# Grouped-query causal attention plus routed and shared experts over normalised tokens

A Trainium2 kernel in raw Bass, and a series of changes to it. Each change is traced through the code, then its result is given.

The kernel adds causal attention, a shared expert and top-2 routed experts to `y`, which holds 8 blocks of 128 tokens. Eight key heads run in turn, each over two batches and four query blocks; DVE's `slot(g, b, i, ...)` handles one block, and the 31 expert tiles are interleaved with key heads 1 to 7. TensorE writes scores, transposes and products into eight PSUM banks, DVE takes row maxima and subtracts low parts, ScalarE takes exponentials and high parts, Pool splits weights, normalises probabilities and issues the indirect DMAs, and the sync engine loads and stores. Products use a high and a low part of each operand. Ordering between engines is by hand-counted semaphores; `count` derives many of their targets from key head, batch and step.

## The inputs

The reference program's inputs, by name, type and shape:

~~~text
L0_attn_x: float32 [2, 512, 512]
L0_attn_Wq: float32 [4096, 512]
L0_attn_Wk: float32 [1024, 512]
L0_attn_Wv: float32 [1024, 512]
L0_attn_Wo: float32 [512, 4096]
L0_ffn_router_w: float32 [512, 16]
L0_ffn_router_b: float32 [16]
L0_ffn_router_bias: float32 [16]
L0_ffn_ew1: float32 [16, 512, 128]
L0_ffn_eb1: float32 [16, 128]
L0_ffn_ew2: float32 [16, 512, 128]
L0_ffn_eb2: float32 [16, 128]
L0_ffn_ew3: float32 [16, 128, 512]
L0_ffn_eb3: float32 [16, 512]
L0_ffn_sw1: float32 [512, 256]
L0_ffn_sb1: float32 [256]
L0_ffn_sw2: float32 [512, 256]
L0_ffn_sb2: float32 [256]
L0_ffn_sw3: float32 [256, 512]
L0_ffn_sb3: float32 [512]
~~~

## The kernel

This version passes the check below. Parts that the changes do not touch are left out, as marked.

~~~python
from contextlib import ExitStack
import numpy as np
import concourse.bass as bass
from concourse import mybir
F32 = mybir.dt.float32
F32R = mybir.dt.float32r
BF16 = mybir.dt.bfloat16
I32 = mybir.dt.int32
ALU = mybir.AluOpType
ACT = mybir.ActivationFunctionType
AX_X = mybir.AxisListType.X
P = 128
B, T, D = 2, 512, 512
TB = T // P
NB = B * TB
HC = D // P
HEADS, KV = 32, 8
G = HEADS // KV
E, GROUPS, TOPG, TOPK = 16, 4, 2, 2
EG = E // GROUPS
TILES = 31
PER_HEAD = 5
XROWS = TILES * P
EPS = 1e-5
BIG = 3.0e38
MASKED = -1.0e38
TR_BANKS, ROUTE_BANK = (5, 6, 0, 1), 7
LT_BANKS = (3, 4)
UP_BANKS, LIN_BANKS, DOWN_BANKS = (0, 1), (2, 3), (4, 5, 6, 7)
S_BANKS, MOE_BANK, PROJ_BANK, OUT_BANK, PT_BANKS, OT_BANK = (0, 1), 2, 3, 4, (5, 6), 7
FIRST_Q_BANKS, FIRST_KV_BANKS, FIRST_KT_BANK = (0, 1, 4, 5), (2, 3), 6
LAST_OUT_BANK = 3
SHARE = [((0, 1), (2, 3)), ((0, 1), (2, 3)), ((0,), (1,), (2,), (3,)), ((0,), (1,), (2,), (3,))]
HALVES = [((0,), (1,)), ((0,), (1,)), ((0, 1), (2, 3)), ((0, 1), (2, 3))]
USES = 12
USE0 = [0, 2, 4, 8]
TRS = 10
TR0 = [0, 1, 3, 6]
KV_ORDER, Q_ORDER = 2, (3, 4, 5, 6)
PROB_WIDTH = (3 * P, 4 * P)
ZERO_PARTS = ((0, 8), (8, 16), (16, 24), (24, 31))
def wait_count(eng, sem, value):
    if not isinstance(value, int) or value > 0:
        eng.wait_ge(sem, value)
def count(per_step, g, b, k):
    return (2 * per_step) * g + (per_step * b + k)
def block_before(g, b, i, n=1):
    i -= n
    return (g, b, i) if i >= 0 else (g, 0, i + TB) if b else (g - 1, 1, i + TB)
def tile_of(g, m):
    return PER_HEAD * g + (m - PER_HEAD)
def build(nc, x, wq, wkv, wo, shared, sb3, w12, w3, b12, b3, router_w, router_b, router_bias,
          q_cos, q_sin, k_rot, out):
    x_slots = nc.dram_tensor("x_slots", (XROWS, D), F32).ap()
    y_slots = nc.dram_tensor("y_slots", (XROWS, D), F32).ap()
# ... lines 56 to 59 left out
    with ExitStack() as ctx:
        def sb(name, shape, dt=F32, stack=ctx):
            return stack.enter_context(nc.sbuf_tensor(name, shape, dt))
        def sem(name):
            return ctx.enter_context(nc.semaphore(name))
        y = sb("y", [P, NB, D])
        xT_hi = sb("xT_hi", [P, HC, B * T], F32R)
        xT_lo = sb("xT_lo", [P, HC, B * T], F32R)
        ident = sb("ident", [P, P])
        qc = sb("qc", [P, T])
        qs = sb("qs", [P, T])
        kr = sb("kr", [P, TB, 3, 64])
        causal = sb("causal", [P, TB * P])
        slots = sb("slots", [P, 2 * NB], I32)
        slot_gate = sb("slot_gate", [P, 2 * NB])
        tile_expert = sb("tile_expert", [P, 32], I32)
        bank = [ctx.enter_context(nc.psum_tensor(f"bank{i}", [P, 512], F32)) for i in range(8)]
        with ExitStack() as raws:
            w12_raw = sb("w12_raw", [P, HC, 2 * P], stack=raws)
            w3_raw = sb("w3_raw", [P, D], stack=raws)
        with ExitStack() as routing:
            xn = sb("xn", [P, NB, D], stack=routing)
# ... lines 82 to 184 left out
        kT_psum, kT_hi_ok, kT_split = sem("kT_psum"), sem("kT_hi_ok"), sem("kT_split")
        s_psum, max_ok, exps_ok, rsum_ok, prob_ok = (sem(n) for n in ("s_psum", "max_ok", "exps_ok", "rsum_ok", "prob_ok"))
        pT_psum, pT_hi_ok, pT_split, pv_done = (sem(n) for n in ("pT_psum", "pT_hi_ok", "pT_split", "pv_done"))
        oT_hi_ok, oT_split, o_psum, o_added = (sem(n) for n in ("oT_hi_ok", "oT_split", "o_psum", "o_added"))
        xg_in, w12_in, w3_in, eb12_in, b3_in = (sem(n) for n in ("xg_in", "w12_in", "w3_in", "eb12_in", "b3_in"))
        w12_hi_ok, w12_split, w3_hi_ok, w3_split = (sem(n) for n in ("w12_hi_ok", "w12_split", "w3_hi_ok", "w3_split"))
        xgT_psum, xgT_hi_ok, xgT_split = (sem(n) for n in ("xgT_psum", "xgT_hi_ok", "xgT_split"))
        eup_psum, act_in_ok, lin_ok, eexp_ok, esig_ok = (sem(n) for n in ("eup_psum", "act_in_ok", "lin_ok", "eexp_ok", "esig_ok"))
        einv_ok, eh_ok, hT_psum, hT_hi_ok, hT_split = (sem(n) for n in ("einv_ok", "eh_ok", "hT_psum", "hT_hi_ok", "hT_split"))
        edown_psum, moe_y_ok, y_stored = sem("edown_psum"), sem("moe_y_ok"), sem("y_stored")
        gath_in = [sem(f"gath_in{s}") for s in range(8)]
        combined = sem("combined")
        stored = sem("stored")
        pool_free, dve_free = sem("pool_free"), sem("dve_free")
        block = ctx.enter_context(nc.Block())
        @block.sync
        def _(sp):
            for n in range(NB):
                sp.dma_start(y[:, n, :], xt[n]).then_inc(x_in[n], 16)
            sp.dma_start(rw[:, :, :], router_w.rearrange("(c p) e -> p c e", p=P)).then_inc(small_in, 16)
            sp.dma_start(rb[:, 0, :], router_b.partition_broadcast(P)).then_inc(small_in, 16)
            sp.dma_start(rb[:, 1, :], router_bias.partition_broadcast(P)).then_inc(small_in, 16)
            for s in range(2):
# ... lines 208 to 214 left out
            sp.dma_start(kr[:, :, :, :], k_rot).then_inc(tables_in, 16)
            sp.wait_ge(zeros_ok, 1)
            for n0, n1 in ZERO_PARTS:
                sp.dma_start(x_slots[P * n0:P * n1, :].rearrange("(p n) (m d) -> p (n m) d", p=P, m=2),
                             zeros[:, :].unsqueeze(1).broadcast_to([P, 2 * (n1 - n0), D // 2])).then_inc(zeroed, 16)
            def row(t, n):
                return t[bass.ds(n, 1), :, :].rearrange("a p n -> (a p) n")
            def load_wq(g, h):
                sp.wait_ge(q_psum, count(4, g, 1, h + 1))
                sp.dma_start(wq_raw[:, h, :], row(wq, G * g + (G + h))).then_inc(wq_in[h], 16)
            def load_wkv(g):
                sp.wait_ge(kv_psum, count(2, g, 1, 2))
                sp.dma_start(wkv_raw[:, :, :, :].rearrange("p c k o -> p (c k o)"),
                             wkv[bass.ds(g + 1, 1), :, :, :, :].rearrange("a p c k o -> (a p) (c k o)")).then_inc(wkv_in, 16)
# ... lines 229 to 234 left out
            def load_x(k):
                wait_count(sp, xgT_psum, k)
                sp.dma_start(xg[:, :], xs_tiles[bass.ds(k, 1), :, :].rearrange("a p d -> (a p) d")).then_inc(xg_in, 16)
                return sp.value_load(tile_expert[0:1, bass.ds(k, 1)], min_val=0, max_val=E - 1)
            def load_w12(k, e):
                wait_count(sp, eup_psum, k)
                sp.dma_start(w12_raw[:, :, :].rearrange("p c n -> p (c n)"), row(w12, e)).then_inc(w12_in, 16)
            def load_b12(k, e):
                wait_count(sp, act_in_ok, k)
                sp.dma_start(eb12[:, :, :].rearrange("p m n -> p (m n)"),
                             b12[bass.ds(e, 1), :].partition_broadcast(P).rearrange("p a n -> p (a n)")).then_inc(eb12_in, 16)
            def load_w3(k, e):
                wait_count(sp, edown_psum, k)
                sp.dma_start(w3_raw[:, :], row(w3, e)).then_inc(w3_in, 16)
            def store_y(k):
                sp.wait_ge(moe_y_ok, k + 1)
                sp.dma_start(ys_tiles[bass.ds(k, 1), :, :].rearrange("a p d -> (a p) d"), moe_y[:, :])\
                  .then_inc(y_stored, 16)
            def load_b3(k, e):
                wait_count(sp, y_stored, 16 * k)
                sp.dma_start(moe_y[:, :], b3[bass.ds(e, 1), :].partition_broadcast(P)
                             .rearrange("p a n -> p (a n)")).then_inc(b3_in, 16)
# ... lines 257 to 309 left out
            load_b3(0, e)
            with sp.Fori(1, KV - 1) as g:
                key_head(g)
            for c in range(G):
                load_wo(KV - 1, c)
            store_y(TILES - 1)
            for n in range(NB):
                sp.wait_ge(o_added, 8 * (KV - 1) + n + 1)
                sp.wait_ge(combined, 2 * n + 2)
                sp.dma_start(ot[n], y[:, n, :]).then_inc(stored, 16)
            sp.wait_ge(stored, 16 * NB)
        @block.gpsimd
        def _(pool):
            nc.gpsimd.memset(ident[:, :], 0.0).then_inc(consts, 1)
            nc.gpsimd.memset(causal[:, :], 0.0).then_inc(consts, 1)
            nc.gpsimd.memset(before[:, :, :], 1.0).then_inc(consts, 1)
            nc.gpsimd.memset(earlier[:, :], 1.0).then_inc(consts, 1)
            nc.gpsimd.memset(ones16[:, :], 1.0).then_inc(consts, 1)
            pool.wait_ge(consts, 5)
            nc.gpsimd.affine_select(out=ident[:, :], in_=ident[:, :], compare_op=ALU.not_equal, fill=1.0, base=0,
                                    pattern=[[-1, P]], channel_multiplier=1).then_inc(consts, 1)
            diagonal = causal[:, (TB - 1) * P:TB * P]
            nc.gpsimd.affine_select(out=diagonal, in_=diagonal, compare_op=ALU.is_ge, fill=MASKED, base=0,
                                    pattern=[[-1, P]], channel_multiplier=1).then_inc(consts, 1)
            nc.gpsimd.affine_select(out=before[:, :, :], in_=before[:, :, :], compare_op=ALU.is_gt, fill=0.0, base=0,
                                    pattern=[[1, E], [-1, E]], channel_multiplier=0).then_inc(consts, 1)
            nc.gpsimd.affine_select(out=earlier[:, :], in_=earlier[:, :], compare_op=ALU.is_gt, fill=0.0, base=0,
                                    pattern=[[1, P]], channel_multiplier=-1).then_inc(consts, 1)
            def split(hi, lo, src, hi_ok, lo_ok, n):
                nc.gpsimd.tensor_scalar(hi, src, 1.0, 1.0, ALU.mult, ALU.mult).then_inc(hi_ok, 1)
                pool.wait_ge(hi_ok, n)
                nc.gpsimd.tensor_tensor(lo, src, hi.bitcast(F32), ALU.subtract).then_inc(lo_ok, 1)
            nc.gpsimd.memset(zeros[:, :], 0.0).then_inc(zeros_ok, 1)
            for s in range(2):
                pool.wait_ge(eraw_in[s], 16)
                for m in range(2):
                    split(ew_hi[:, s, m, :], ew_lo[:, s, m, :], eraw[:, s, m * D:(m + 1) * D],
                          ew_hi_ok, ew_split, 2 * s + m + 1)
            pool.wait_ge(out_bias_in, 16)
            for n in range(NB):
                pool.wait_ge(xn_ready, n + 1)
                nc.gpsimd.tensor_tensor(y[:, n, :], y[:, n, :], out_bias[:, :], ALU.add).then_inc(y_biased, 1)
            for s in range(2):
                split(ew_hi[:, s, 2, :], ew_lo[:, s, 2, :], eraw[:, s, 2 * D:3 * D], ew_hi_ok, ew_split, 5 + s)
            def add_q(g, b, h):
                pool.wait_ge(q_turned, count(4, g, b, h + 1))
                wait_count(pool, q_split, count(4, g, b, h))
                nc.gpsimd.tensor_tensor(rot[:, 0, :], rot[:, 0, :], rot[:, 1, :], ALU.add).then_inc(q_summed, 1)
            def add_k(g, b, i):
                pool.wait_ge(k_turned, count(2, g, b, i + 1))
                nc.gpsimd.tensor_tensor(ksum[:, 2 * i:2 * i + 2, :], krot[:, 0], krot[:, 1], ALU.add)\
                    .then_inc(k_summed, 1)
            def split_q(g, h):
                pool.wait_ge(wq_in[h], 16 * g + 16)
                pool.sem_inc(pool_free, 1)
                split(wq_hi[:, h, :], wq_lo[:, h, :], wq_raw[:, h, :], w_hi_ok, w_split, 6 * g + Q_ORDER[h])
            def split_kv(g):
                pool.wait_ge(wkv_in, 16 * g + 16)
                pool.sem_inc(pool_free, 1)
                for k in range(2):
                    part = slice(2 * k, 2 * k + 2)
                    split(wkv_hi[:, part], wkv_lo[:, part], wkv_raw[:, part], w_hi_ok, w_split, 6 * g + (k + 1))
            def split_w12(k):
                pool.wait_ge(w12_in, 16 * k + 16)
                pool.sem_inc(pool_free, 1)
                for n in range(2):
                    part = slice(2 * n, 2 * n + 2)
                    split(w12_hi[:, part], w12_lo[:, part], w12_raw[:, part], w12_hi_ok, w12_split, 2 * k + (n + 1))
            def split_w3(k):
                pool.wait_ge(w3_in, 16 * k + 16)
                pool.sem_inc(pool_free, 1)
                split(w3_hi[:, :], w3_lo[:, :], w3_raw[:, :], w3_hi_ok, w3_split, k + 1)
            def normalise(g, b, i):
                pool.wait_ge(rsum_ok, count(4, g, b, i + 1))
                pool.sem_inc(pool_free, 1)
                for h in range(G):
                    row = prob[i % 2][:, h, 0:P * (i + 1)]
                    last = nc.gpsimd.tensor_scalar(row, row, rsum[:, G * i + h:G * i + h + 1], 1.0, ALU.mult, ALU.mult)
                last.then_inc(prob_ok, 1)
            def scatter(n):
                pool.wait_ge(slots_ok, 1)
                pool.wait_ge(zeroed, 16 * len(ZERO_PARTS))
                for j in range(2):
                    nc.gpsimd.indirect_dma_start(
                        out=x_slots, out_offset=bass.IndirectOffsetOnAxis(ap=slots[:, j * NB + n:j * NB + n + 1], axis=0),
                        in_=xn[:, n, :], in_offset=None, bounds_check=XROWS - 1).then_inc(scattered[n], 16)
            def gather(n, j):
                s = 2 * (n % TB) + j
                if n == 0 and j == 0:
                    pool.wait_ge(y_stored, 16 * TILES)
                if n >= TB:
                    pool.wait_ge(combined, 2 * (n - TB) + j + 1)
                nc.gpsimd.indirect_dma_start(
                    out=gath[:, s, :], out_offset=None, in_=y_slots,
                    in_offset=bass.IndirectOffsetOnAxis(ap=slots[:, j * NB + n:j * NB + n + 1], axis=0),
# ... lines 405 to 409 left out
            add_k(0, 0, 1)
            def step(g, b, more, tiles, place_x=False, collect=False):
                ng, nb = (g, 1) if b == 0 else (g + 1, 0)
                feeds = more or b == 0
# ... lines 414 to 467 left out
        def _(act):
# ... lines 469 to 483 left out
            for t in range(4):
# ... lines 485 to 487 left out
                nc.scalar.activation(act_out[:, t % 2, :], bank[UP_BANKS[t % 2]][:, :], ACT.Silu,
                                     bias=eraw[:, s, 3 * D:3 * D + 1]).then_inc(silu_ok, 1)
                act.wait_ge(h_ok, t + 1)
                nc.scalar.activation(h_hi[:, s, b, :], hid[:, t % 2, :], ACT.Copy).then_inc(h_hi_ok, 1)
            def hi_q(g, b, h, turned=rot):
                act.wait_ge(q_summed, count(4, g, b, h + 1))
                nc.scalar.activation(q_hi[:, b, h, :], turned[:, 0, :], ACT.Copy).then_inc(q_hi_ok, 1)
            def hi_v(g, b, i, at=PROJ_BANK):
                act.wait_ge(k_turned, count(2, g, b, i + 1))
# ... lines 497 to 500 left out
            def hi_kT(g, b, at=PROJ_BANK):
                act.wait_ge(kT_psum, count(1, g, b, 1))
                nc.scalar.activation(kT_hi[:, b, :], bank[at][:, :], ACT.Copy).then_inc(kT_hi_ok, 1)
            def exps(g, b, i, m):
                use = USE0[i] + m
                act.wait_ge(max_ok, count(USES, g, b, use + 1))
                for k, h in enumerate(SHARE[i][m]):
                    col = slice(G * i + h, G * i + h + 1)
                    last = nc.scalar.activation(prob[i % 2][:, h, 0:P * (i + 1)],
                                                bank[S_BANKS[use % 2]][:, 256 * k:256 * k + P * (i + 1)], ACT.Exp,
                                                bias=nmax[:, col], scale=-1.0, accum_out=psum_row[:, col])
                last.then_inc(exps_ok, 1)
            def hi_oT(pg, pb, pi):
                act.wait_ge(pv_done, count(TRS, pg, pb, TR0[pi] + pi + 1))
                wait_count(act, o_psum, count(4 * G, pg, pb, G * (pi - 1)))
                nc.scalar.activation(oT_hi[:, pi % 2], bank[OT_BANK].rearrange("p (h t) -> p h t", h=G), ACT.Copy)\
                    .then_inc(oT_hi_ok, 1)
            def hi_pT(g, b, n):
                act.wait_ge(pT_psum, count(TRS, g, b, n + 1))
                wait_count(act, pv_done, count(TRS, g, b, n - 1))
                nc.scalar.activation(pT_hi[:, n % 2, :], bank[PT_BANKS[n % 2]][:, :], ACT.Copy).then_inc(pT_hi_ok, 1)
# ... lines 522 to 528 left out
            def hi_wo(g, c):
                act.wait_ge(wo_in[c], 16 * g + 16)
                nc.scalar.activation(wo_hi[:, c, :], wo_raw[:, c, :], ACT.Copy).then_inc(wo_hi_ok, 1)
# ... lines 532 to 536 left out
            def expert_sigmoid(k):
                act.wait_ge(act_in_ok, k + 1)
                wait_count(act, eh_ok, k)
                nc.scalar.activation(sig[:, :], act_in[:, 0, :], ACT.Exp, scale=-1.0).then_inc(eexp_ok, 1)
                act.wait_ge(eexp_ok, k + 1)
                nc.scalar.activation(sig[:, :], sig[:, :], ACT.Copy, bias=1.0).then_inc(esig_ok, 1)
            def hi_hT(k):
                act.wait_ge(hT_psum, k + 1)
                wait_count(act, edown_psum, k)
                nc.scalar.activation(hT_hi[:, :], bank[MOE_BANK][:, 2 * P:3 * P], ACT.Copy).then_inc(hT_hi_ok, 1)
            def moe(g, b, i, point, tiles):
                at = (b, i, point)
                if tiles:
                    if at == (0, 0, "late"):
                        hi_xg(tile_of(g, 0))
                    if at == (0, 1, "mid"):
                        expert_sigmoid(tile_of(g, 0))
                    if at == (0, 1, "late"):
                        hi_hT(tile_of(g, 0))
                if tiles == PER_HEAD:
                    if at == (0, 2, "mid"):
                        hi_xg(tile_of(g, 1))
                    if at == (0, 2, "end"):
                        expert_sigmoid(tile_of(g, 1))
                    if at == (0, 3, "start"):
                        hi_hT(tile_of(g, 1))
                    if at == (0, 3, "late"):
                        hi_xg(tile_of(g, 2))
                    if at == (1, 0, "mid"):
                        expert_sigmoid(tile_of(g, 2))
                    if at == (1, 0, "late"):
                        hi_hT(tile_of(g, 2))
                    if at == (1, 1, "mid"):
                        hi_xg(tile_of(g, 3))
                    if at == (1, 1, "end"):
                        expert_sigmoid(tile_of(g, 3))
                    if at == (1, 2, "mid"):
                        hi_hT(tile_of(g, 3))
                    if at == (1, 3, "start"):
                        hi_xg(tile_of(g, 4))
                    if at == (1, 3, "mid"):
                        expert_sigmoid(tile_of(g, 4))
                    if at == (1, 3, "late"):
                        hi_hT(tile_of(g, 4))
            def slot(g, b, i, more, begun, tiles):
# ... lines 582 to 633 left out
                if begun:
                    hi_oT(*last)
            def key_head(g, more, tiles, first=False):
                for n in range(B * TB):
                    slot(g, n // TB, n % TB, more, n > 0 or not first, tiles)
# ... lines 639 to 646 left out
        def _(dve):
            done = [0]
            def link(ins):
                done[0] += 1
                ins.then_inc(chain, 1)
                dve.wait_ge(chain, done[0])
# ... lines 653 to 659 left out
            var, std, inv, tmp = (lnt[:, k, :] for k in range(4))
            nc.vector.tensor_scalar(var, mv[:, :, 1], EPS, None, ALU.add).then_inc(var_ready, 1)
            dve.wait_ge(std_ready, 1)
            link(nc.vector.reciprocal(inv, std))
# ... lines 664 to 680 left out
            def hidden(t):
# ... lines 682 to 685 left out
                nc.vector.scalar_tensor_tensor(h, bank[LIN_BANKS[t % 2]][:, :], eraw[:, s, 3 * D + 1:3 * D + 2],
                                               act_out[:, t % 2, :], ALU.add, ALU.mult).then_inc(h_ok, 1)
                dve.wait_ge(h_ok, t + 1)
                dve.wait_ge(h_hi_ok, t + 1)
                nc.vector.tensor_tensor(h_lo[:, s, b, :], h, h_hi[:, s, b, :].bitcast(F32), ALU.subtract)\
                    .then_inc(h_split, 1)
            def over_blocks(row):
                return row.unsqueeze(1).broadcast_to([P, NB, E])
            def over_experts(col):
                return col.unsqueeze(2).broadcast_to([P, NB, E])
            dve.wait_ge(logits_ok, 1)
# ... lines 697 to 700 left out
            dve.wait_ge(exp_ok, 1)
            link(nc.vector.tensor_reduce(red[:, 1, :], score, AX_X, ALU.add))
            link(nc.vector.reciprocal(red[:, 2, :], red[:, 1, :]))
            link(nc.vector.tensor_tensor(score, score, over_experts(red[:, 2, :]), ALU.mult))
            link(nc.vector.tensor_tensor(score, score, over_blocks(rb[:, 1, :]), ALU.add))
            def top(result, v, n, k, between=lambda t: None):
                v_i = v.unsqueeze(3).broadcast_to([P, NB, n, n])
                v_j = v.unsqueeze(2).broadcast_to([P, NB, n, n])
                more, same = beat[:, 0, :, 0:n, 0:n], beat[:, 1, :, 0:n, 0:n]
                link(nc.vector.tensor_tensor(more, v_j, v_i, ALU.is_gt))
                link(nc.vector.tensor_tensor(same, v_j, v_i, ALU.is_equal))
                between(1)
                link(nc.vector.tensor_tensor(same, same, before[:, 0:n, 0:n].unsqueeze(1).broadcast_to([P, NB, n, n]),
                                             ALU.mult))
                link(nc.vector.tensor_tensor(more, more, same, ALU.add))
                between(2)
                link(nc.vector.tensor_reduce(result, more, AX_X, ALU.add))
                link(nc.vector.tensor_scalar(result, result, float(k), None, ALU.is_lt))
            dve.wait_ge(consts, 9)
            in_groups = score.rearrange("p n (g e) -> p n g e", g=GROUPS)
            link(nc.vector.tensor_reduce(grp[:, 0], in_groups, AX_X, ALU.max))
            top(grp[:, 1], grp[:, 0], GROUPS, TOPG)
            link(nc.vector.tensor_scalar(grp[:, 2], grp[:, 1], -1.0, BIG, ALU.add, ALU.mult))
            masked_groups = masked.rearrange("p n (g e) -> p n g e", g=GROUPS)
            link(nc.vector.tensor_tensor(masked_groups, in_groups,
                                         grp[:, 1].unsqueeze(3).broadcast_to([P, NB, GROUPS, EG]), ALU.mult))
            link(nc.vector.tensor_tensor(masked_groups, masked_groups,
                                         grp[:, 2].unsqueeze(3).broadcast_to([P, NB, GROUPS, EG]), ALU.add))
            hidden(0)
            top(chosen[:, :, :], masked, E, TOPK, between=hidden)
            nc.vector.tensor_copy(chosen16[:, :, :], chosen[:, :, :]).then_inc(chosen_ok, 1)
            nc.vector.tensor_tensor(gate_of[:, :, :], score, chosen[:, :, :], ALU.mult)
            def add_down(n):
                dve.wait_ge(down_psum, n + 1)
                dve.wait_ge(y_biased, n + 1)
                nc.vector.tensor_tensor(y[:, n, :], y[:, n, :], bank[DOWN_BANKS[n % 4]][:, :], ALU.add)\
                    .then_inc(down_added, 1)
            hidden(3)
            for n in range(NB):
                add_down(n)
            def row_places():
# ... lines 742 to 773 left out
                link(nc.vector.tensor_tensor(spare, gate_of[:, :, :], spare, ALU.subtract))
                nc.vector.tensor_reduce(slot_gate[:, 0:NB], spare, AX_X, ALU.add).then_inc(slots_ok, 1)
            dve.wait_ge(tables_in, 48)
            def turn_q1(g, b, h, at=PROJ_BANK, turned=rot):
# ... lines 778 to 803 left out
                src = bank[at].rearrange("p (n k o) -> p n k o", n=2, k=2)[:, :, 1, :]
                dve.wait_ge(v_hi_ok, count(2, g, b, i + 1))
                nc.vector.tensor_tensor(v_lo[:, b, 2 * i:2 * i + 2, :], src, v_hi[:, b, 2 * i:2 * i + 2, :].bitcast(F32),
                                        ALU.subtract).then_inc(v_split, 1)
            def lo_kT(g, b, at=PROJ_BANK):
                dve.wait_ge(kT_hi_ok, count(1, g, b, 1))
                nc.vector.tensor_tensor(kT_lo[:, b, :], bank[at][:, :], kT_hi[:, b, :].bitcast(F32),
                                        ALU.subtract).then_inc(kT_split, 1)
            def maxima(g, b, i, m):
                use, width = USE0[i] + m, P * (i + 1)
                dve.wait_ge(s_psum, count(USES, g, b, use + 1))
                dve.sem_inc(dve_free, 1)
                for k, h in enumerate(SHARE[i][m]):
                    s = bank[S_BANKS[use % 2]][:, 256 * k:256 * k + width]
                    last = nc.vector.tensor_tensor_reduce(s, s, causal[:, TB * P - width:TB * P], -1.0, -MASKED * 3.0,
                                                          ALU.add, ALU.min, nmax[:, G * i + h:G * i + h + 1])
                last.then_inc(max_ok, 1)
            def inverse_sums(g, b, i):
                dve.wait_ge(exps_ok, count(USES, g, b, USE0[i] + len(SHARE[i])))
                nc.vector.reciprocal(rsum[:, G * i:G * i + G], psum_row[:, G * i:G * i + G]).then_inc(rsum_ok, 1)
            def lo_oT(pg, pb, pi):
                dve.wait_ge(oT_hi_ok, count(4, pg, pb, pi + 1))
                nc.vector.tensor_tensor(oT_lo[:, pi % 2], bank[OT_BANK].rearrange("p (h t) -> p h t", h=G),
                                        oT_hi[:, pi % 2].bitcast(F32), ALU.subtract).then_inc(oT_split, 1)
            def add_out(pg, pb, pi, at=OUT_BANK):
                dve.wait_ge(o_psum, count(4 * G, pg, pb, G * (pi + 1)))
                n = TB * pb + pi
                nc.vector.tensor_tensor(y[:, n, :], y[:, n, :], bank[at][:, :], ALU.add).then_inc(o_added, 1)
            def lo_pT(g, b, n):
                dve.wait_ge(pT_hi_ok, count(TRS, g, b, n + 1))
# ... lines 834 to 839 left out
            for h in range(G):
# ... lines 841 to 847 left out
                dve.wait_ge(q_turned, h + 1)
                nc.vector.tensor_tensor(turned[:, 0, :], turned[:, 0, :], turned[:, 1, :], ALU.add).then_inc(q_summed, 1)
            lo_q(0, 0, TB - 1, first_rot[1])
            def lo_wo(g, c):
                dve.wait_ge(wo_hi_ok, 4 * g + (c + 1))
                nc.vector.tensor_tensor(wo_lo[:, c, :], wo_raw[:, c, :], wo_hi[:, c, :].bitcast(F32),
                                        ALU.subtract).then_inc(wo_split, 1)
# ... lines 855 to 858 left out
            def add_b12(k):
                dve.wait_ge(eup_psum, k + 1)
                dve.wait_ge(eb12_in, 16 * k + 16)
                nc.vector.tensor_tensor(act_in[:, :, :], bank[MOE_BANK][:, 0:2 * P].rearrange("p (m n) -> p m n", m=2),
                                        eb12[:, :, :], ALU.add).then_inc(act_in_ok, 1)
                dve.wait_ge(act_in_ok, k + 1)
                nc.vector.tensor_tensor(act_in[:, 1, :], act_in[:, 0, :], act_in[:, 1, :], ALU.mult).then_inc(lin_ok, 1)
# ... lines 866 to 875 left out
            def add_b3(k):
                dve.wait_ge(edown_psum, k + 1)
                dve.wait_ge(b3_in, 16 * k + 16)
                nc.vector.tensor_tensor(moe_y[:, :], bank[MOE_BANK][:, :], moe_y[:, :], ALU.add).then_inc(moe_y_ok, 1)
            def combine(n, j):
                s = 2 * (n % TB) + j
                dve.wait_ge(gath_in[s], 16 * (n // TB) + 16)
                if j == 1:
                    dve.wait_ge(combined, 2 * n + 1)
                nc.vector.scalar_tensor_tensor(y[:, n, :], gath[:, s, :], slot_gate[:, j * NB + n:j * NB + n + 1],
                                               y[:, n, :], ALU.mult, ALU.add).then_inc(combined, 1)
            def moe(g, b, i, point, tiles):
                at = (b, i, point)
                if tiles:
                    if at == (0, 0, "late"):
                        lo_xg(tile_of(g, 0))
                    if at == (0, 1, "start"):
                        add_b12(tile_of(g, 0))
                    if at == (0, 1, "mid"):
                        expert_hidden(tile_of(g, 0))
                    if at == (0, 1, "late"):
                        lo_hT(tile_of(g, 0))
                    if at == (0, 2, "start"):
                        add_b3(tile_of(g, 0))
                if tiles == PER_HEAD:
                    if at == (0, 2, "mid"):
                        lo_xg(tile_of(g, 1))
                    if at == (0, 2, "late"):
                        add_b12(tile_of(g, 1))
                    if at == (0, 2, "end"):
                        expert_hidden(tile_of(g, 1))
                    if at == (0, 3, "start"):
                        lo_hT(tile_of(g, 1))
                    if at == (0, 3, "mid"):
                        add_b3(tile_of(g, 1))
                    if at == (0, 3, "late"):
                        lo_xg(tile_of(g, 2))
                    if at == (1, 0, "start"):
                        add_b12(tile_of(g, 2))
                    if at == (1, 0, "mid"):
                        expert_hidden(tile_of(g, 2))
                    if at == (1, 0, "late"):
                        lo_hT(tile_of(g, 2))
                    if at == (1, 1, "start"):
                        add_b3(tile_of(g, 2))
                    if at == (1, 1, "mid"):
                        lo_xg(tile_of(g, 3))
                    if at == (1, 1, "late"):
                        add_b12(tile_of(g, 3))
                    if at == (1, 1, "end"):
                        expert_hidden(tile_of(g, 3))
                    if at == (1, 2, "mid"):
                        lo_hT(tile_of(g, 3))
                    if at == (1, 2, "late"):
                        add_b3(tile_of(g, 3))
                    if at == (1, 3, "start"):
                        lo_xg(tile_of(g, 4))
                    if at == (1, 3, "mid"):
                        add_b12(tile_of(g, 4))
                    if at == (1, 3, "past"):
                        expert_hidden(tile_of(g, 4))
                    if at == (1, 3, "late"):
                        lo_hT(tile_of(g, 4))
                    if at == (1, 3, "after"):
                        add_b3(tile_of(g, 4))
                if tiles == 1 and b == 1 and point == "late":
                    dve.wait_ge(o_added, 8 * (KV - 1) + i + 2)
                    for n in (2 * i, 2 * i + 1):
                        combine(n, 0)
                        combine(n, 1)
            def slot(g, b, i, more, begun, begun2, tiles):
                following = (g, 1) if b == 0 else (g + 1, 0)
                feeds = more or b == 0
                last = block_before(g, b, i)
                values = [last[:2] + (TR0[last[2]] + j,) for j in range(last[2] + 1)] if begun else []
                if feeds and i == 1:
# ... lines 952 to 1010 left out
                if feeds and i == 3:
                    turn_q1(*following, 3)
                    turn_q2(*following, 3)
                moe(g, b, i, "end", tiles)
                if b == 0 and i == 1:
                    lo_wo(g, 0)
                    lo_wo(g, 1)
                if begun:
                    lo_oT(*last)
                if tiles == 1 and b == 1:
                    dve.wait_ge(combined, 2 * (2 * i + 2))
                if begun2:
                    add_out(*block_before(g, b, i, 2))
                moe(g, b, i, "after", tiles)
                if isinstance(g, int) and (g, b, i) == (0, 0, 1):
                    row_places()
            def key_head(g, more, tiles, first=False):
                for n in range(B * TB):
                    slot(g, n // TB, n % TB, more, n > 0 or not first, n > 1 or not first, tiles)
            key_head(0, True, 0, first=True)
            with dve.Fori(1, KV - 1) as g:
                key_head(g, True, PER_HEAD)
            key_head(KV - 1, False, 1)
            for j in range(TB):
                lo_pT(KV - 1, 1, TR0[TB - 1] + j)
            add_out(KV - 1, 1, TB - 2)
            lo_oT(KV - 1, 1, TB - 1)
            add_out(KV - 1, 1, TB - 1, LAST_OUT_BANK)
        @block.tensor
        def _(pe):
            def product(dst, terms, stop=True):
                for k, (a_hi, a_lo, c_hi, c_lo) in enumerate(terms):
                    nc.tensor.matmul(dst, a_lo, c_hi, start=k == 0, stop=False)
                    nc.tensor.matmul(dst, a_hi, c_lo, start=False, stop=False)
                    last = nc.tensor.matmul(dst, a_hi, c_hi, start=False, stop=stop and k == len(terms) - 1)
                return last
            pe.wait_ge(consts, 9)
            for n in range(B * HC):
                c, b = n % HC, n // HC
                pe.wait_ge(xn_ready, TB * (b + 1))
                wait_count(pe, xT_ok, n - 3)
                for k in range(TB):
                    last = nc.tensor.transpose(bank[TR_BANKS[n % 4]][:, k * P:(k + 1) * P],
                                               xn[:, TB * b + k, c * P:(c + 1) * P], ident[:, :])
                last.then_inc(xT_psum, 1)
            pe.wait_ge(rw_ok, 1)
            pe.wait_ge(xT_ok, B * HC)
            for b in range(B):
                span = slice(b * T, (b + 1) * T)
                last = product(bank[LT_BANKS[b]][0:E, :],
                               [(rw_hi[:, c, :], rw_lo[:, c, :], xT_hi[:, c, span], xT_lo[:, c, span])
                                for c in range(HC)])
# ... lines 1063 to 1140 left out
            def transpose_k(g, b, at=None):
# ... lines 1142 to 1144 left out
                for k in range(TB):
                    last = nc.tensor.transpose(bank[PROJ_BANK if at is None else at][:, k * P:(k + 1) * P], ksum[:, k, :], ident[:, :])
                last.then_inc(kT_psum, 1)
            def scores(g, b, i, half):
                if i == 0:
                    pe.wait_ge(kT_split, count(1, g, b, 1))
                    pe.wait_ge(q_split, count(4, g, b, (2, 4)[half]))
                width = max(256, P * (i + 1))
                cols = slice(i * P, (i + 1) * P)
                for m in HALVES[i][half]:
                    use = USE0[i] + m
                    wait_count(pe, exps_ok, count(USES, g, b, use - 1))
                    for k, h in enumerate(SHARE[i][m]):
                        s = bank[S_BANKS[use % 2]]
                        last = product(s[:, 256 * k:256 * k + width],
                                [(q_hi[:, b, h, cols], q_lo[:, b, h, cols], kT_hi[:, b, 0:width], kT_lo[:, b, 0:width])])
                    last.then_inc(s_psum, 1)
            def transpose_p(g, b, i, j):
                n = TR0[i] + j
                if j == 0:
                    pe.wait_ge(prob_ok, count(4, g, b, i + 1))
                wait_count(pe, pT_split, count(TRS, g, b, n - 1))
                for h in range(G):
                    last = nc.tensor.transpose(bank[PT_BANKS[n % 2]][:, h * P:(h + 1) * P],
                                               prob[i % 2][:, h, j * P:(j + 1) * P], ident[:, :])
                last.then_inc(pT_psum, 1)
            def values(g, b, i, j):
# ... lines 1172 to 1175 left out
                a_hi, a_lo, c_hi, c_lo = v_hi[:, b, j, :], v_lo[:, b, j, :], pT_hi[:, n % 2, :], pT_lo[:, n % 2, :]
                nc.tensor.matmul(bank[OT_BANK][:, :], a_lo, c_hi, start=j == 0, stop=False)
                nc.tensor.matmul(bank[OT_BANK][:, :], a_hi, c_lo, start=False, stop=False)
                nc.tensor.matmul(bank[OT_BANK][:, :], a_hi, c_hi, start=False, stop=j == i).then_inc(pv_done, 1)
            def project_out(pg, pb, pi, h, wo_of=None, at=None):
                if wo_of is not None:
                    pe.wait_ge(wo_split, 4 * wo_of + (h + 1))
                if h == 0:
                    pe.wait_ge(oT_split, count(4, pg, pb, pi + 1))
                    if at is None:
                        wait_count(pe, o_added, count(4, pg, pb, pi))
                dst, k = bank[OUT_BANK if at is None else at][:, :], pi % 2
                nc.tensor.matmul(dst, oT_lo[:, k, h], wo_hi[:, h, :], start=h == 0, stop=False)
# ... lines 1189 to 1216 left out
            def transpose_h(k):
                pe.wait_ge(eh_ok, k + 1)
                nc.tensor.transpose(bank[MOE_BANK][:, 2 * P:3 * P], act_in[:, 0, :], ident[:, :]).then_inc(hT_psum, 1)
            def expert_down(k):
                pe.wait_ge(hT_split, k + 1)
# ... lines 1222 to 1224 left out
            def moe(g, b, i, point, tiles):
                at = (b, i, point)
                if tiles:
                    if at == (0, 0, 1):
                        transpose_x(tile_of(g, 0))
                    if at == (0, 0, 2):
                        expert_up(tile_of(g, 0))
                    if at == (0, 1, 1):
                        transpose_h(tile_of(g, 0))
                    if at == (0, 1, 2):
                        expert_down(tile_of(g, 0))
                if tiles == PER_HEAD:
                    if at == (0, 2, 0):
                        transpose_x(tile_of(g, 1))
                    if at == (0, 2, 1):
                        expert_up(tile_of(g, 1))
                    if at == (0, 2, 2):
                        transpose_h(tile_of(g, 1))
                    if at == (0, 3, 0):
                        expert_down(tile_of(g, 1))
                    if at == (0, 3, 1):
                        transpose_x(tile_of(g, 2))
                    if at == (0, 3, 2):
                        expert_up(tile_of(g, 2))
                    if at == (1, 0, 1):
                        transpose_h(tile_of(g, 2))
                    if at == (1, 0, 2):
                        expert_down(tile_of(g, 2))
                    if at == (1, 1, 0):
                        transpose_x(tile_of(g, 3))
                    if at == (1, 1, 1):
                        expert_up(tile_of(g, 3))
                    if at == (1, 2, 0):
                        transpose_h(tile_of(g, 3))
                    if at == (1, 2, 1):
                        expert_down(tile_of(g, 3))
                    if at == (1, 2, 2):
                        transpose_x(tile_of(g, 4))
                    if at == (1, 3, 0):
                        expert_up(tile_of(g, 4))
                    if at == (1, 3, 1):
                        transpose_h(tile_of(g, 4))
                    if at == (1, 3, 2):
                        expert_down(tile_of(g, 4))
            def slot(g, b, i, more, begun, begun2, tiles):
# ... lines 1270 to 1314 left out
                if isinstance(g, int) and (g, b, i) == (0, 0, 0):
                    ranks()
            def key_head(g, more, tiles, first=False):
                for n in range(B * TB):
                    slot(g, n // TB, n % TB, more, n > 0 or not first, n > 1 or not first, tiles)
# ... lines 1320 to 1352 left out
def kernel(L0_attn_x, L0_attn_Wq, L0_attn_Wk, L0_attn_Wv, L0_attn_Wo, L0_ffn_router_w, L0_ffn_router_b,
# ... lines 1354 to 1356 left out
    from concourse.bass_utils import run_bass_kernel_spmd
    def heads(w, n):
        return np.asarray(w).reshape(n, P, HC, P).transpose(0, 3, 2, 1).reshape(n, P, D)
    def halves(w):
        w = np.asarray(w)
        return np.moveaxis(w.reshape(*w.shape[:-1], 2, P), -2, 0)
    def rows(w1):
        return w1.reshape(2, HC, P, P).transpose(0, 2, 1, 3).reshape(2, P, D)
# ... lines 1365 to 1390 left out
    args = [nc.dram_tensor(k, a.shape, mybir.dt.from_np(a.dtype), kind="ExternalInput").ap()
            for k, a in arrays.items()]
    result = nc.dram_tensor("result", (B * T, D), F32, kind="ExternalOutput").ap()
# ... lines 1394 to 1397 left out
~~~

## The check

Each version is built for the chip and then run in the instruction-level simulator with its race detector on. The run must end, and the outputs must be finite and agree with the reference within bounds. A version can fail by a data race (a PSUM bank conflict among them), a semaphore race, a deadlock, NaN or inf, wrong values, a read of memory that it has not written, or a refusal by the build. The simulator fills memory that was never written with NaN and refuses most reads of bytes that still belong to an earlier tile.

## Change 1, to the kernel above

This one passes the check and is taken as given; a later change starts from it.

~~~diff
--- before.py
+++ after.py
@@ -939,7 +939,6 @@
                     if at == (1, 3, "after"):
                         add_b3(tile_of(g, 4))
                 if tiles == 1 and b == 1 and point == "late":
-                    dve.wait_ge(o_added, 8 * (KV - 1) + i + 2)
                     for n in (2 * i, 2 * i + 1):
                         combine(n, 0)
                         combine(n, 1)
~~~

## Change 2, on top of change 1

~~~diff
--- before.py
+++ after.py
@@ -66,10 +66,11 @@
         xT_hi = sb("xT_hi", [P, HC, B * T], F32R)
         xT_lo = sb("xT_lo", [P, HC, B * T], F32R)
         ident = sb("ident", [P, P])
+        ident16 = sb("ident16", [P, P], BF16)
         qc = sb("qc", [P, T])
         qs = sb("qs", [P, T])
         kr = sb("kr", [P, TB, 3, 64])
-        causal = sb("causal", [P, TB * P])
+        causal = sb("causal", [P, P], BF16)
         slots = sb("slots", [P, 2 * NB], I32)
         slot_gate = sb("slot_gate", [P, 2 * NB])
         tile_expert = sb("tile_expert", [P, 32], I32)
@@ -195,7 +196,7 @@
         gath_in = [sem(f"gath_in{s}") for s in range(8)]
         combined = sem("combined")
         stored = sem("stored")
-        pool_free, dve_free = sem("pool_free"), sem("dve_free")
+        pool_free = sem("pool_free")
         block = ctx.enter_context(nc.Block())
         @block.sync
         def _(sp):
@@ -321,15 +322,16 @@
         @block.gpsimd
         def _(pool):
             nc.gpsimd.memset(ident[:, :], 0.0).then_inc(consts, 1)
+            nc.gpsimd.memset(ident16[:, :], 0.0).then_inc(consts, 1)
             nc.gpsimd.memset(causal[:, :], 0.0).then_inc(consts, 1)
             nc.gpsimd.memset(before[:, :, :], 1.0).then_inc(consts, 1)
             nc.gpsimd.memset(earlier[:, :], 1.0).then_inc(consts, 1)
             nc.gpsimd.memset(ones16[:, :], 1.0).then_inc(consts, 1)
-            pool.wait_ge(consts, 5)
-            nc.gpsimd.affine_select(out=ident[:, :], in_=ident[:, :], compare_op=ALU.not_equal, fill=1.0, base=0,
-                                    pattern=[[-1, P]], channel_multiplier=1).then_inc(consts, 1)
-            diagonal = causal[:, (TB - 1) * P:TB * P]
-            nc.gpsimd.affine_select(out=diagonal, in_=diagonal, compare_op=ALU.is_ge, fill=MASKED, base=0,
+            pool.wait_ge(consts, 6)
+            for m in (ident, ident16):
+                nc.gpsimd.affine_select(out=m[:, :], in_=m[:, :], compare_op=ALU.not_equal, fill=1.0, base=0,
+                                        pattern=[[-1, P]], channel_multiplier=1).then_inc(consts, 1)
+            nc.gpsimd.affine_select(out=causal[:, :], in_=causal[:, :], compare_op=ALU.is_ge, fill=MASKED, base=0,
                                     pattern=[[-1, P]], channel_multiplier=1).then_inc(consts, 1)
             nc.gpsimd.affine_select(out=before[:, :, :], in_=before[:, :, :], compare_op=ALU.is_gt, fill=0.0, base=0,
                                     pattern=[[1, E], [-1, E]], channel_multiplier=0).then_inc(consts, 1)
@@ -508,7 +510,7 @@
                     col = slice(G * i + h, G * i + h + 1)
                     last = nc.scalar.activation(prob[i % 2][:, h, 0:P * (i + 1)],
                                                 bank[S_BANKS[use % 2]][:, 256 * k:256 * k + P * (i + 1)], ACT.Exp,
-                                                bias=nmax[:, col], scale=-1.0, accum_out=psum_row[:, col])
+                                                bias=nmax[:, col], accum_out=psum_row[:, col])
                 last.then_inc(exps_ok, 1)
             def hi_oT(pg, pb, pi):
                 act.wait_ge(pv_done, count(TRS, pg, pb, TR0[pi] + pi + 1))
@@ -716,7 +718,7 @@
                 between(2)
                 link(nc.vector.tensor_reduce(result, more, AX_X, ALU.add))
                 link(nc.vector.tensor_scalar(result, result, float(k), None, ALU.is_lt))
-            dve.wait_ge(consts, 9)
+            dve.wait_ge(consts, 11)
             in_groups = score.rearrange("p n (g e) -> p n g e", g=GROUPS)
             link(nc.vector.tensor_reduce(grp[:, 0], in_groups, AX_X, ALU.max))
             top(grp[:, 1], grp[:, 0], GROUPS, TOPG)
@@ -810,14 +812,12 @@
                 nc.vector.tensor_tensor(kT_lo[:, b, :], bank[at][:, :], kT_hi[:, b, :].bitcast(F32),
                                         ALU.subtract).then_inc(kT_split, 1)
             def maxima(g, b, i, m):
-                use, width = USE0[i] + m, P * (i + 1)
+                heads = SHARE[i][m]
+                use, k = USE0[i] + m, len(heads)
+                s = bank[S_BANKS[use % 2]][:, :].rearrange("p (k s) -> p k s", k=k)[:, :, 0:P * (i + 1)]
                 dve.wait_ge(s_psum, count(USES, g, b, use + 1))
-                dve.sem_inc(dve_free, 1)
-                for k, h in enumerate(SHARE[i][m]):
-                    s = bank[S_BANKS[use % 2]][:, 256 * k:256 * k + width]
-                    last = nc.vector.tensor_tensor_reduce(s, s, causal[:, TB * P - width:TB * P], -1.0, -MASKED * 3.0,
-                                                          ALU.add, ALU.min, nmax[:, G * i + h:G * i + h + 1])
-                last.then_inc(max_ok, 1)
+                col = G * i + heads[0]
+                nc.vector.tensor_reduce(nmax[:, col:col + k], s, AX_X, ALU.max, negate=True).then_inc(max_ok, 1)
             def inverse_sums(g, b, i):
                 dve.wait_ge(exps_ok, count(USES, g, b, USE0[i] + len(SHARE[i])))
                 nc.vector.reciprocal(rsum[:, G * i:G * i + G], psum_row[:, G * i:G * i + G]).then_inc(rsum_ok, 1)
@@ -1016,8 +1016,6 @@
                     lo_wo(g, 1)
                 if begun:
                     lo_oT(*last)
-                if tiles == 1 and b == 1:
-                    dve.wait_ge(combined, 2 * (2 * i + 2))
                 if begun2:
                     add_out(*block_before(g, b, i, 2))
                 moe(g, b, i, "after", tiles)
@@ -1043,7 +1041,7 @@
                     nc.tensor.matmul(dst, a_hi, c_lo, start=False, stop=False)
                     last = nc.tensor.matmul(dst, a_hi, c_hi, start=False, stop=stop and k == len(terms) - 1)
                 return last
-            pe.wait_ge(consts, 9)
+            pe.wait_ge(consts, 11)
             for n in range(B * HC):
                 c, b = n % HC, n // HC
                 pe.wait_ge(xn_ready, TB * (b + 1))
@@ -1155,8 +1153,12 @@
                     wait_count(pe, exps_ok, count(USES, g, b, use - 1))
                     for k, h in enumerate(SHARE[i][m]):
                         s = bank[S_BANKS[use % 2]]
-                        last = product(s[:, 256 * k:256 * k + width],
-                                [(q_hi[:, b, h, cols], q_lo[:, b, h, cols], kT_hi[:, b, 0:width], kT_lo[:, b, 0:width])])
+                        product(s[:, 256 * k:256 * k + width],
+                                [(q_hi[:, b, h, cols], q_lo[:, b, h, cols], kT_hi[:, b, 0:width], kT_lo[:, b, 0:width])],
+                                stop=False)
+                        diagonal = 256 * k + P * i
+                        last = nc.tensor.matmul(s[:, diagonal:diagonal + P], ident16[:, :], causal[:, :],
+                                                start=False, stop=True)
                     last.then_inc(s_psum, 1)
             def transpose_p(g, b, i, j):
                 n = TR0[i] + j
~~~

The change adds the causal mask through an `ident16` matmul, takes negated maxima with `tensor_reduce`, and removes the wait on `combined` before `add_out`. Two things are to be checked: whether each `add_out` reads a row of `y` only after `combine`'s last earlier write to it is complete, and whether the mask matmul accumulates onto the right diagonal columns of each head's scores.

In key head 7, slot `(7, 1, 1)` calls `combine` on rows 2 and 3 at `"late"`, then ends with `add_out(*block_before(g, b, i, 2))`, which is block `(7, 0, 3)`, row 3. `combine(3, 1)` starts once `combined` is `2 * n + 1 = 7`, and its own write of row 3 makes it 8. The deleted line waited for `2 * (2 * 1 + 2) = 8`. What `add_out` still waits for is `o_psum`; that projection needs `oT_split` at 60 and `o_added` at 59, both raised in slot `(7, 1, 0)`. `combine` raises only `combined`, so row 3 is read with no wait on its last write. Slot `(7, 1, 0)` escapes: it combines rows 0 and 1 and adds row 2.

`lo_oT` stands between the two. By the Trainium skill, "VectorE: DVE Perf Modes", one intervening DVE op removed such a stale read, so the chip may well read the row right; the race detector still demands the wait.

The mask lands at `256 * k + P * i`, the last 128 of the `P * (i + 1)` columns read for each head, with `start=False`. That place holds; row 3 is the race.

Verdict: it fails with a data race.

Result: the version failed with a data race.

~~~text
RaceCondition: Single-core race (core 0)
READ(y) without proper synchronization with prior op WRITE(y) which is DVE instruction #1280, but this READ is only synchronized with DVE instructions through #1279.
Prior Instruction I-3260 : DVE TensorScalarPtr wait:S[combined]>=7 out=[dt.float32@y_set+1536:[[4096, 128], [1, 512]]] in=[dt.float32@gath_set+3584:[[4096, 128], [1, 512]], dt.float32@slot_gate_set+11:[[16, 128], [1, 1]], dt.float32@y_set+1536:[[4096, 128], [1, 512]]] op0=AluOpType.mult reverse0=False op1=AluOpType.add reverse1=False apply_transpose=False is_tensor_scalar_addr=False is_scalar_tensor_tensor=True is_tensor_tensor_scan=False negate_second_output=False  update:S[combined]++1
[cut]
~~~

## Change 3, to the kernel above

~~~diff
--- before.py
+++ after.py
@@ -66,10 +66,11 @@
         xT_hi = sb("xT_hi", [P, HC, B * T], F32R)
         xT_lo = sb("xT_lo", [P, HC, B * T], F32R)
         ident = sb("ident", [P, P])
+        ident16 = sb("ident16", [P, P], BF16)
         qc = sb("qc", [P, T])
         qs = sb("qs", [P, T])
         kr = sb("kr", [P, TB, 3, 64])
-        causal = sb("causal", [P, TB * P])
+        causal = sb("causal", [P, P], BF16)
         slots = sb("slots", [P, 2 * NB], I32)
         slot_gate = sb("slot_gate", [P, 2 * NB])
         tile_expert = sb("tile_expert", [P, 32], I32)
@@ -195,7 +196,7 @@
         gath_in = [sem(f"gath_in{s}") for s in range(8)]
         combined = sem("combined")
         stored = sem("stored")
-        pool_free, dve_free = sem("pool_free"), sem("dve_free")
+        pool_free = sem("pool_free")
         block = ctx.enter_context(nc.Block())
         @block.sync
         def _(sp):
@@ -321,15 +322,16 @@
         @block.gpsimd
         def _(pool):
             nc.gpsimd.memset(ident[:, :], 0.0).then_inc(consts, 1)
+            nc.gpsimd.memset(ident16[:, :], 0.0).then_inc(consts, 1)
             nc.gpsimd.memset(causal[:, :], 0.0).then_inc(consts, 1)
             nc.gpsimd.memset(before[:, :, :], 1.0).then_inc(consts, 1)
             nc.gpsimd.memset(earlier[:, :], 1.0).then_inc(consts, 1)
             nc.gpsimd.memset(ones16[:, :], 1.0).then_inc(consts, 1)
-            pool.wait_ge(consts, 5)
-            nc.gpsimd.affine_select(out=ident[:, :], in_=ident[:, :], compare_op=ALU.not_equal, fill=1.0, base=0,
-                                    pattern=[[-1, P]], channel_multiplier=1).then_inc(consts, 1)
-            diagonal = causal[:, (TB - 1) * P:TB * P]
-            nc.gpsimd.affine_select(out=diagonal, in_=diagonal, compare_op=ALU.is_ge, fill=MASKED, base=0,
+            pool.wait_ge(consts, 6)
+            for m in (ident, ident16):
+                nc.gpsimd.affine_select(out=m[:, :], in_=m[:, :], compare_op=ALU.not_equal, fill=1.0, base=0,
+                                        pattern=[[-1, P]], channel_multiplier=1).then_inc(consts, 1)
+            nc.gpsimd.affine_select(out=causal[:, :], in_=causal[:, :], compare_op=ALU.is_ge, fill=MASKED, base=0,
                                     pattern=[[-1, P]], channel_multiplier=1).then_inc(consts, 1)
             nc.gpsimd.affine_select(out=before[:, :, :], in_=before[:, :, :], compare_op=ALU.is_gt, fill=0.0, base=0,
                                     pattern=[[1, E], [-1, E]], channel_multiplier=0).then_inc(consts, 1)
@@ -508,7 +510,7 @@
                     col = slice(G * i + h, G * i + h + 1)
                     last = nc.scalar.activation(prob[i % 2][:, h, 0:P * (i + 1)],
                                                 bank[S_BANKS[use % 2]][:, 256 * k:256 * k + P * (i + 1)], ACT.Exp,
-                                                bias=nmax[:, col], scale=-1.0, accum_out=psum_row[:, col])
+                                                bias=nmax[:, col], accum_out=psum_row[:, col])
                 last.then_inc(exps_ok, 1)
             def hi_oT(pg, pb, pi):
                 act.wait_ge(pv_done, count(TRS, pg, pb, TR0[pi] + pi + 1))
@@ -810,14 +812,12 @@
                 nc.vector.tensor_tensor(kT_lo[:, b, :], bank[at][:, :], kT_hi[:, b, :].bitcast(F32),
                                         ALU.subtract).then_inc(kT_split, 1)
             def maxima(g, b, i, m):
-                use, width = USE0[i] + m, P * (i + 1)
+                heads = SHARE[i][m]
+                use, k = USE0[i] + m, len(heads)
+                s = bank[S_BANKS[use % 2]][:, :].rearrange("p (k s) -> p k s", k=k)[:, :, 0:P * (i + 1)]
                 dve.wait_ge(s_psum, count(USES, g, b, use + 1))
-                dve.sem_inc(dve_free, 1)
-                for k, h in enumerate(SHARE[i][m]):
-                    s = bank[S_BANKS[use % 2]][:, 256 * k:256 * k + width]
-                    last = nc.vector.tensor_tensor_reduce(s, s, causal[:, TB * P - width:TB * P], -1.0, -MASKED * 3.0,
-                                                          ALU.add, ALU.min, nmax[:, G * i + h:G * i + h + 1])
-                last.then_inc(max_ok, 1)
+                col = G * i + heads[0]
+                nc.vector.tensor_reduce(nmax[:, col:col + k], s, AX_X, ALU.max, negate=True).then_inc(max_ok, 1)
             def inverse_sums(g, b, i):
                 dve.wait_ge(exps_ok, count(USES, g, b, USE0[i] + len(SHARE[i])))
                 nc.vector.reciprocal(rsum[:, G * i:G * i + G], psum_row[:, G * i:G * i + G]).then_inc(rsum_ok, 1)
@@ -1044,7 +1044,7 @@
                     nc.tensor.matmul(dst, a_hi, c_lo, start=False, stop=False)
                     last = nc.tensor.matmul(dst, a_hi, c_hi, start=False, stop=stop and k == len(terms) - 1)
                 return last
-            pe.wait_ge(consts, 9)
+            pe.wait_ge(consts, 11)
             for n in range(B * HC):
                 c, b = n % HC, n // HC
                 pe.wait_ge(xn_ready, TB * (b + 1))
@@ -1156,8 +1156,12 @@
                     wait_count(pe, exps_ok, count(USES, g, b, use - 1))
                     for k, h in enumerate(SHARE[i][m]):
                         s = bank[S_BANKS[use % 2]]
-                        last = product(s[:, 256 * k:256 * k + width],
-                                [(q_hi[:, b, h, cols], q_lo[:, b, h, cols], kT_hi[:, b, 0:width], kT_lo[:, b, 0:width])])
+                        product(s[:, 256 * k:256 * k + width],
+                                [(q_hi[:, b, h, cols], q_lo[:, b, h, cols], kT_hi[:, b, 0:width], kT_lo[:, b, 0:width])],
+                                stop=False)
+                        diagonal = 256 * k + P * i
+                        last = nc.tensor.matmul(s[:, diagonal:diagonal + P], ident16[:, :], causal[:, :],
+                                                start=False, stop=True)
                     last.then_inc(s_psum, 1)
             def transpose_p(g, b, i, j):
                 n = TR0[i] + j
~~~

The change moves the causal mask into a bf16 matmul in `scores`, replaces the masked reduction in `maxima` by a negated maximum, and raises PE's `consts` wait to 11. Two things are to be checked: whether the vector engine's reads of `before` are ordered after its `affine_select`, and whether the mask matmul adds to the finished scores of the right head and columns.

Pool raises `consts` in queue order: six memsets reach 6, then `ident` 7, `ident16` 8, `causal` 9, `before` 10, `earlier` 11. `dve.wait_ge(consts, 9)` alone stops short of `before`. PE, however, opens with `pe.wait_ge(consts, 11)`, which needs every increment, and the logit `product` into `LT_BANKS` stands behind it. DVE passes `dve.wait_ge(logits_ok, 1)`, by its name raised (in lines left out) once those logits are ready, ahead of its first `top`, where `before` is read. The path from the logits therefore orders the read.

`product` fills at least 256 columns per head, then `ident16` times `causal` adds with `start=False` at `256 * k + P * i`: columns 0 and 256 for `i` 0, 128 and 384 for 1, 256 for 2, 384 for 3. The next head's `start=True` clears the bank's written bits but no data (the Trainium skill, "PSUM — Partial Sum Buffer"), and the previous head's mask is already issued.

`s_psum` rises on the last mask matmul, and matmuls complete in order. `maxima` leaves scores unnegated and `nmax` at minus the maximum, which fits the default scale.

Verdict: it passes the check.

Result: the version passed the check.

## Change 4, on top of change 3

This one passes the check and is taken as given; later changes start from it.

~~~diff
--- before.py
+++ after.py
@@ -390,7 +390,6 @@
                 last.then_inc(prob_ok, 1)
             def scatter(n):
                 pool.wait_ge(slots_ok, 1)
-                pool.wait_ge(zeroed, 16 * len(ZERO_PARTS))
                 for j in range(2):
                     nc.gpsimd.indirect_dma_start(
                         out=x_slots, out_offset=bass.IndirectOffsetOnAxis(ap=slots[:, j * NB + n:j * NB + n + 1], axis=0),
@@ -718,7 +717,7 @@
                 between(2)
                 link(nc.vector.tensor_reduce(result, more, AX_X, ALU.add))
                 link(nc.vector.tensor_scalar(result, result, float(k), None, ALU.is_lt))
-            dve.wait_ge(consts, 9)
+            dve.wait_ge(consts, 11)
             in_groups = score.rearrange("p n (g e) -> p n g e", g=GROUPS)
             link(nc.vector.tensor_reduce(grp[:, 0], in_groups, AX_X, ALU.max))
             top(grp[:, 1], grp[:, 0], GROUPS, TOPG)
~~~

## Change 5, on top of change 4

~~~diff
--- before.py
+++ after.py
@@ -390,6 +390,7 @@
                 last.then_inc(prob_ok, 1)
             def scatter(n):
                 pool.wait_ge(slots_ok, 1)
+                pool.wait_ge(zeroed, 16 * len(ZERO_PARTS))
                 for j in range(2):
                     nc.gpsimd.indirect_dma_start(
                         out=x_slots, out_offset=bass.IndirectOffsetOnAxis(ap=slots[:, j * NB + n:j * NB + n + 1], axis=0),
~~~

The change puts a wait for `zeroed` to reach `16 * len(ZERO_PARTS)` back into `scatter`, ahead of its two indirect DMAs. Two things are to be checked: whether the zero stores can all complete without anything that Pool issues after this wait, and whether that count orders every zero store to `x_slots` before the rows that `scatter` writes.

The four zero stores sit on the sync engine behind `sp.wait_ge(zeros_ok, 1)`. That increment comes from Pool's memset of `zeros`, which precedes the definition of `scatter` and so all its calls. The memset itself follows `pool.wait_ge(consts, 6)`, and Pool's first six memsets supply those six counts. Once issued, a store needs no further semaphore. In the printed lines the new wait therefore depends only on Pool instructions in front of it, and the kernel at the top passes with this same wait in the same place, so no circle forms.

Each store adds 16 to `zeroed`, so `16 * len(ZERO_PARTS)` is 64. One store gives at most 16, so 64 needs the full 16 of all four; the Trainium skill, "DMA: Bandwidth & Descriptors", states that only a DMA's full increment means its data has landed. The parts span tiles 0 to 8, 16, 24 and 31 without a gap, 31 times 128 or 3968 rows, which is `XROWS`. `scatter` bounds its rows by `XROWS - 1`, and the wait stands before the `for j in range(2)` loop. Every scattered row is thus written over zeros already in place.

Verdict: it passes the check.

Result: the version passed the check.
